# A change to a kernel

A Trainium2 kernel in raw Bass. Each change is traced through the code before it is run; then its result is given, and at the end why.

## The inputs

The reference program's inputs, by name, type and shape:

~~~text
L0_attn_x: float32 [4, 512, 256]
L0_attn_W_K: float32 [16, 128, 256]
L0_attn_W_Q: float32 [16, 128, 256]
L0_attn_W_V: float32 [16, 128, 256]
L0_attn_W_O: float32 [256, 2048]
L0_ffn_weight: float32 [256, 256]
L0_ffn_bias: float32 [256]
L1_attn_in_proj_w: float32 [256, 8512]
L1_attn_conv_w: float32 [4352, 4]
L1_attn_conv_b: float32 [4352]
L1_attn_dt_bias: float32 [64]
L1_attn_A_log: float32 [64]
L1_attn_D_param: float32 [64]
L1_attn_norm_w: float32 [4096]
L1_attn_out_proj_w: float32 [4096, 256]
L1_ffn_gate_w: float32 [704, 256]
L1_ffn_up_w: float32 [704, 256]
L1_ffn_down_w: float32 [256, 704]
L1_ffn_gate_s: float32 [704]
L1_ffn_up_s: float32 [704]
L1_ffn_down_s: float32 [256]
~~~

## The kernel

This version passes the check below. Parts that the changes do not touch are left out, as marked.

~~~python
from contextlib import ExitStack
import concourse.bass as bass
from concourse import mybir
F32 = mybir.dt.float32
BF16 = mybir.dt.bfloat16
F32R = mybir.dt.float32r
ALU = mybir.AluOpType
ACT = mybir.ActivationFunctionType
AX_X = mybir.AxisListType.X
P = 128
EPS = 1e-5
TAPS = 4
def two_layers(nc, x, wqkv, wo_t, w0, b0, w_pair, w_out, w_bc, w_dt, conv_par, dt_bias, a_log,
               d_col, norm_col, gate_t, up_t, down_t, gate_s, up_s, down_s, out):
    NB, S, D = x.shape
    NH = wqkv.shape[0]
    NT = S // P
    KT = D // P
    NPAIR = w_pair.shape[0]
    MH = dt_bias.shape[0]
    HD = P // 2
    F = gate_t.shape[2]
    FT = -(-F // P)
# ... lines 24 to 30 stand in the diff
    FEEDS = [(a, c) for a in range(NT) for c in range(a + 1, NT)]
    with ExitStack() as ctx:
        def sb(name, shape, dt=F32):
            return ctx.enter_context(nc.sbuf_tensor(name, shape, dt))
        def sem(name):
            return ctx.enter_context(nc.semaphore(name))
        bank = [ctx.enter_context(nc.psum_tensor(f"bank{i}", [P, 512], F32)) for i in range(8)]
        ident = sb("ident", [P, P])
        ident_bf = sb("ident_bf", [P, P], BF16)
        causal_bf = sb("causal_bf", [P, P], BF16)
        upto = sb("upto", [P, P])
        after = sb("after", [P, P])
        ones = sb("ones", [P, P])
        minus_half = sb("minus_half", [P, NT])
        wo_sb = sb("wo_sb", [P, NH, D])
        w0_sb = sb("w0_sb", [P, KT, D])
        w0_abs = sb("w0_abs", [P, KT])
        w0_sign = sb("w0_sign", [P, KT, D])
        w0_t = sb("w0_t", [P, KT, D])
        b0_bc = sb("b0_bc", [P, D])
        wbc_sb = sb("wbc_sb", [P, KT, 2 * P])
        wdt_sb = sb("wdt_sb", [P, KT, MH])
        conv_sb = sb("conv_sb", [P, NPAIR + 2, TAPS + 1])
        dtb_bc = sb("dtb_bc", [P, MH])
        exp_a = sb("exp_a", [P, MH])
        d_sb = sb("d_sb", [P, NPAIR])
# ... lines 57 to 59 left out
        dw_sb = sb("dw_sb", [P, FT, D])
        gs_sb = sb("gs_sb", [P, FT])
        us_sb = sb("us_sb", [P, FT])
        ds_bc = sb("ds_bc", [P, D])
        x_sb = sb("x_sb", [P, NT, D])
        xn = sb("xn", [P, NT, D])
        xn_t = sb("xn_t", [P, KT, W])
# ... lines 67 to 74 left out
        raw_out = sb("raw_out", [P, 2, D])
        wo_r = sb("wo_r", [P, 2, 2, D], F32R)
        xn_r = sb("xn_r", [P, 2, KT, W], F32R)
# ... lines 78 to 81 left out
        shared = sb("shared", [P, NH * W])
        z_t = shared[:].rearrange("p (h w) -> p h w", h=NH)
        n_mix, n_xw, n_ffn = 4 * NT * P, len(FEEDS) * P, FT * W
        mix = shared[:, 0:n_mix].rearrange("p (a h w) -> p a h w", a=2, h=2)
        x_w = shared[:, n_mix:n_mix + n_xw].rearrange("p (f q) -> p f q", f=len(FEEDS))
        f_hid = shared[:, n_mix + n_xw:n_mix + n_xw + n_ffn].rearrange("p (f w) -> p f w", f=FT)
        f_at = n_mix + n_xw + n_ffn
        f_half = shared[:, f_at:f_at + 2 * W].rearrange("p (a w) -> p a w", a=2)
        f_th = shared[:, f_at + 2 * W:f_at + 4 * W].rearrange("p (a w) -> p a w", a=2)
        x2 = sb("x2", [P, NT, D])
        place = sb("place", [P, 11 * W])
        prob = place[:, 0:2 * NP].rearrange("p (a n) -> p a n", a=2)
# ... lines 94 to 100 stand in the diff
        v_r = place_r[:, 4 * W:8 * W].rearrange("p (a i t e) -> p a i t e", a=2, i=2, t=NT)
        prob_r = place_r[:, 8 * W:8 * W + 2 * NP].rearrange("p (i n) -> p i n", i=2)
        hid_r = place_r[:, 0:4 * W].rearrange("p (a i w) -> p a i w", a=2, i=2)
        conv_acc = sb("conv_acc", [P, W])
        conv_th = sb("conv_th", [P, W])
        gate_th = sb("gate_th", [P, W])
        b_t = sb("b_t", [P, W])
        c_t = sb("c_t", [P, W])
        b_sb = sb("b_sb", [P, NT, P])
        cb = sb("cb", [P, NT, P])
# ... lines 111 to 121 stand in the diff
        sumsq = sb("sumsq", [P, W])
        ms_eps = sb("ms_eps", [P, NT])
        rms = sb("rms", [P, NT])
        f_silu = place[:, 4 * W:5 * W]
        res = xn
        y_out = x2
        s_loads = sem("loads")
        s_consts = sem("consts")
        s_x_in = sem("x_in")
        s_stored = sem("stored")
# ... lines 132 to 151 left out
        s_exp_done = sem("exp_done")
# ... lines 153 to 170 left out
        s_da_ready = sem("da_ready")
# ... lines 172 to 176 left out
        s_conv_tanh = sem("conv_tanh")
        s_conv_silu = sem("conv_silu")
# ... lines 179 to 188 left out
        s_mix_exp1 = sem("mix_exp1")
        s_mix_ready = sem("mix_ready")
# ... lines 191 to 194 left out
        s_state_ev = sem("state_ev")
        s_grow_ev = sem("grow_ev")
        s_off_done = sem("off_done")
        s_off_scaled = sem("off_scaled")
        s_skip_done = sem("skip_done")
        s_diag_done = sem("diag_done")
        s_y_ready = sem("y_ready")
        s_hid_ready = sem("hid_ready")
        s_squared = sem("squared")
# ... lines 204 to 220 left out
        s_w_ready = sem("w_ready")
# ... lines 222 to 224 left out
        s_q_hi = sem("q_hi")
        s_k_hi = sem("k_hi")
        s_v_hi = sem("v_hi")
        s_pt_a_hi = sem("pt_a_hi")
        s_pt_b_hi = sem("pt_b_hi")
# ... lines 230 to 242 stand in the diff
        s_hid_hi = sem("hid_hi")
        s_hid_split = sem("hid_split")
        s_w_in0 = sem("w_in0")
        s_w_in1 = sem("w_in1")
        s_out_in0 = sem("out_in0")
# ... lines 248 to 262 stand in the diff
                (wo_sb[:], wo_t), (w0_sb[:], w0), (b0_bc[:], b0.unsqueeze(0).to_broadcast([P, D])),
                (wbc_sb[:], w_bc), (wdt_sb[:], w_dt), (conv_sb[:], conv_par),
                (dtb_bc[:], dt_bias.unsqueeze(0).to_broadcast([P, MH])),
                (exp_a[:], a_log.unsqueeze(0).to_broadcast([P, MH])),
                (d_sb[:], d_col), (norm_sb[:], norm_col), (gw_sb[:], gate_t), (uw_sb[:], up_t),
# ... lines 268 to 270 left out
                (ds_bc[:], down_s.unsqueeze(0).to_broadcast([P, D])),
            ]
            assert len(resident) == N_LOADS
            for dst, src in resident:
                sp.dma_start(dst, src).then_inc(s_loads, 16)
            with sp.Fori(0, NB) as b:
                sp.wait_ge(s_x2_done, b + 1)
                sp.dma_start(x_sb[:], x[bass.ds(b, 1), :, :].rearrange("b (t p) d -> p (b t) d", p=P)).then_inc(s_x_in, 16)
                with sp.Fori(0, NH // 2) as i:
                    for par in range(2):
                        sp.wait_ge(s_w_ready, b * SLOTS + i * 2 + par + 1)
                        sp.dma_start(raw[:, par, :], wqkv[bass.ds(i * 2 + par, 1), :, :].rearrange("h p w -> p (h w)")).then_inc(w_in[par], 16)
                with sp.Fori(0, NPAIR // 2) as i:
                    for par in range(2):
                        sp.wait_ge(s_w_ready, b * SLOTS + NH + i * 2 + par + 1)
                        sp.dma_start(raw[:, par, 0:2 * D], w_pair[bass.ds(i * 2 + par, 1), :, :].rearrange("h p w -> p (h w)")).then_inc(w_in[par], 16)
                        sp.wait_ge(s_out_ready, b * NPAIR + i * 2 + par + 1)
                        sp.dma_start(raw_out[:, par, :], w_out[bass.ds(i * 2 + par, 1), :, :].rearrange("h p d -> p (h d)")).then_inc(out_in[par], 16)
                sp.wait_ge(s_y_done, b + 2)
                sp.dma_start(out[bass.ds(b, 1), :, :].rearrange("b (t p) d -> p (b t) d", p=P), y_out[:]).then_inc(s_stored, 16)
            sp.wait_ge(s_stored, 16 * NB + 16)
        @block.gpsimd
        def _(pool):
            for free, n in POOL_CREDITS:
                pool.sem_inc(free, n)
            pool.memset(ident[:], 0.0).then_inc(s_consts, 1)
            pool.memset(upto[:], 1.0).then_inc(s_consts, 1)
            pool.memset(after[:], 1.0).then_inc(s_consts, 1)
            pool.memset(ones[:], 1.0).then_inc(s_consts, 1)
            pool.memset(causal_bf[:], 0.0).then_inc(s_consts, 1)
# ... lines 301 to 308 stand in the diff
            pool.affine_select(out=upto[:], in_=upto[:], compare_op=ALU.is_ge, fill=0.0, base=0,
                               pattern=[[1, P]], channel_multiplier=-1)
            pool.affine_select(out=after[:], in_=after[:], compare_op=ALU.is_ge, fill=0.0, base=-1,
                               pattern=[[-1, P]], channel_multiplier=1)
            pool.affine_select(out=causal_bf[:], in_=causal_bf[:], compare_op=ALU.is_ge, fill=-1e10, base=0,
                               pattern=[[-1, P]], channel_multiplier=1).then_inc(s_consts, 1)
# ... lines 315 to 317 left out
            def split_low(slot, par, width):
                pool.wait_ge(s_w_hi, slot + 1)
                pool.tensor_tensor(w_r_flat[par][1][:, 0:width], raw[:, par, 0:width],
                                   w_r_flat[par][0][:, 0:width].bitcast(F32), ALU.subtract).then_inc(s_w_ready, 1)
            def weigh_x(b, n, par):
# ... lines 323 to 326 left out
                for a in range(NT - 1):
                    k = NT - 1 - a
                    o = x_w[:, at:at + k, :].rearrange("p k (h q) -> p k h q", h=2)
                    i0 = x_dt[:, par, a, :].rearrange("p (h q) -> p h q", h=2).unsqueeze(1).to_broadcast([P, k, 2, HD])
                    i1 = dec[:, at:at + k, bass.ds(n * 2, 2)].unsqueeze(3).to_broadcast([P, k, 2, HD])
# ... lines 332 to 337 stand in the diff
                pool.wait_ge(s_summed, N + b + 1)
                pool.tensor_tensor(sumsq[:], sumsq[:], square, ALU.add).then_inc(s_summed, 1)
            with pool.Fori(0, NB) as b:
                rstd_of(b * 2)
                split_low(b * SLOTS, 0, 3 * D)
                split_low(b * SLOTS + 1, 1, 3 * D)
                pool.wait_ge(s_ln_xn, b * 2 + 1)
                pool.wait_ge(s_loads, 16 * N_LOADS)
                pool.tensor_tensor(x_sb[:], x_sb[:], b0_bc[:].unsqueeze(1).to_broadcast([P, NT, D]), ALU.add).then_inc(s_x_bias, 1)
                with pool.Fori(1, NH // 2) as i:
                    for par in range(2):
                        split_low(b * SLOTS + i * 2 + par, par, 3 * D)
# ... lines 350 to 364 stand in the diff
                    for par in range(2):
# ... lines 366 to 371 stand in the diff
        @block.tensor
        def _(pe):
            for free, n in PE_CREDITS:
                pe.sem_inc(free, n)
            mm = pe.matmul
            def mm3(out, w, m, start, stop, **kw):
                for i, (a, b) in enumerate(((0, 1), (1, 0), (0, 0))):
                    ins = mm(out, lhsT=w(a), rhs=m(b), start=(start and i == 0), stop=(stop and i == 2), **kw)
                return ins
            pe.wait_ge(s_consts, NCONST)
            pe.wait_ge(s_setup_dve, 3)
            for o in range(KT):
                for k in range(KT):
                    ins = pe.transpose(bank[0][:, k * D + o * P:k * D + (o + 1) * P], w0_sb[:, o, k * P:(k + 1) * P], ident[:])
            ins.then_inc(s_setup_pe, 1)
            pe.wait_ge(s_setup_dve, 4)
            def turn_norm(k):
                pe.wait_ge(s_ln_xn, k + 1)
                for d in range(KT):
                    for t in range(NT):
                        ins = pe.transpose(bank[d][:, t * P:(t + 1) * P], xn[:, t, d * P:(d + 1) * P], ident[:])
# ... lines 393 to 400 left out
            def project_qk(b, h, par):
                N = b * NH + h
                pe.wait_ge(s_w_ready, b * SLOTS + h + 3)
# ... lines 404 to 415 left out
            def score(b, h, par):
# ... lines 417 to 419 left out
                pe.wait_ge(s_exp_done, N + 1)
# ... lines 421 to 425 left out
            def turn_probs(b, h, par):
# ... lines 427 to 429 left out
                for q in range(NT):
                    ins = pe.transpose(bank[5][:, q * P:(q + 1) * P], prob[:, par, P_AT[q]:P_AT[q] + P], ident[:])
                ins.then_inc(s_turned_a, 1)
                pe.wait_ge(s_pt_b, N + 1)
                for k, q in ((1, 1), (1, 2), (1, 3), (3, 3)):
                    at = PT_AT[k] - PT_AT[1] + (q - k) * P
                    ins = pe.transpose(bank[6][:, at:at + P], prob[:, par, P_AT[q] + k * P:P_AT[q] + (k + 1) * P], ident[:])
                ins.then_inc(s_turned_b, 1)
                pe.wait_ge(s_z_ev, N + 1)
                for q in (2, 3):
                    ins = pe.transpose(bank[7][:, (q - 2) * P:(q - 1) * P], prob[:, par, P_AT[q] + 2 * P:P_AT[q] + 3 * P], ident[:])
                ins.then_inc(s_turned_c, 1)
            def weigh_values(b, h, par):
# ... lines 443 to 447 left out
                for k in range(NT):
                    ins = mm3(bank[7][:, k * P:W], lambda i: v_r[:, par, i, k, :], lambda i: prob_r[:, i, PT_AT[k]:PT_AT[k] + W - k * P],
                              k == 0, True, skip_group_check=True)
                ins.then_inc(s_z_done, 1)
            def out_tile(banks, t):
                return bank[banks[t // 2]][:, (t % 2) * D:(t % 2 + 1) * D]
            def attention_out(b):
                pe.wait_ge(s_z_ev, (b + 1) * NH + 1)
                for t in range(NT):
                    for h in range(NH):
                        mm(out_tile((0, 1), t), lhsT=z_t[:, h, t * P:(t + 1) * P], rhs=wo_sb[:, h, :],
                           start=(h == 0), stop=False)
                    for k in range(KT):
                        ins = mm(out_tile((0, 1), t), lhsT=xn_t[:, k, t * P:(t + 1) * P], rhs=w0_t[:, k, :],
                                 start=False, stop=(k == KT - 1))
                ins.then_inc(s_attn_out, 1)
            def mamba_start(b):
                for i in range(2):
                    for k in range(KT):
                        ins = mm(bank[i][:], lhsT=wbc_sb[:, k, i * P:(i + 1) * P], rhs=xn_t[:, k, :], start=(k == 0), stop=(k == KT - 1))
                    ins.then_inc(s_bc_done, 1)
                for t in range(NT):
                    for k in range(KT):
                        ins = mm(bank[2][:, t * MH:(t + 1) * MH], lhsT=xn_t[:, k, t * P:(t + 1) * P], rhs=wdt_sb[:, k, :],
                                 start=(k == 0), stop=(k == KT - 1))
                ins.then_inc(s_dt_done, 1)
# ... lines 474 to 485 stand in the diff
                    ins = pe.transpose(bank[4][:, t * P:(t + 1) * P], b_t[:, t * P:(t + 1) * P], ident[:])
                ins.then_inc(s_b_turned, 1)
                for t in range(NT):
                    ins = mm(bank[3][:, t * P:(t + 1) * P], lhsT=b_t[:, t * P:(t + 1) * P], rhs=c_t[:, t * P:(t + 1) * P],
                             start=True, stop=True)
                ins.then_inc(s_cb_done, 1)
                pe.wait_ge(s_cum_ev, b + 1)
                for t in range(NT):
                    ins = pe.transpose(bank[7][:, t * MH:(t + 1) * MH], cum[:, t * P:(t + 1) * P], ident[0:MH, 0:MH])
                ins.then_inc(s_cum_turned, 1)
            def project_pair(b, n, par):
                N = b * NPAIR + n
                pe.wait_ge(s_w_ready, b * SLOTS + NH + n + 3)
                pe.wait_ge(s_gate_ready, N + 1)
# ... lines 500 to 512 stand in the diff
                for h, done in ((0, s_cum0_done), (1, s_cum1_done)):
                    mm(bank[3 + h][:].rearrange("p (t i) -> p t i", t=NT), lhsT=causal_bf[:],
                       rhs=ident_bf[:].unsqueeze(1).to_broadcast([P, NT, P]), start=False, stop=True,
                       skip_group_check=True).then_inc(done, 1)
# ... lines 517 to 523 stand in the diff
            def make_states(b, n, par):
                N = b * NPAIR + n
                pe.wait_ge(s_xw_ready, N + 1)
                for c in range(1, NT):
                    into = [i for i, f in enumerate(FEEDS) if f[1] == c]
                    for i in into:
                        ins = mm(bank[2][:, (c - 1) * P:c * P], lhsT=b_sb[:, FEEDS[i][0], :], rhs=x_w[:, i, :],
                                 start=(i == into[0]), stop=(i == into[-1]))
# ... lines 532 to 541 stand in the diff
                pe.wait_ge(s_mix_ready, N + 1)
                pe.wait_ge(s_xdt_ready, N + 1)
                pe.wait_ge(s_y_ready, N + 1)
                for c in range(NT):
                    for h in range(2):
                        ins = mm(bank[5][h * HD:(h + 1) * HD, c * P:(c + 1) * P], lhsT=x_dt[:, par, c, h * HD:(h + 1) * HD],
                                 rhs=mix[:, par, h, c * P:(c + 1) * P], start=True, stop=True)
                ins.then_inc(s_diag_done, 1)
            def project_out(b, n, par, first, last):
                N = b * NPAIR + n
                pe.wait_ge(s_hid_split, N + 2)
                pe.wait_ge(s_out_ready, N + 3)
                for t in range(NT):
                    ins = mm3(out_tile((6, 7), t), lambda i: hid_r[:, par, i, t * P:(t + 1) * P], lambda i: wo_r[:, par, i, :],
                              first and t % 2 == 0, last, skip_group_check=True)
                ins.then_inc(s_projected, 1)
            def ffn(b):
                for f in range(FT):
# ... lines 560 to 564 left out
                    for k in range(KT):
                        ins = mm(bank[o][0:m, :], lhsT=gw_sb[:, k, f * P:f * P + m], rhs=xn_t[:, k, :], start=(k == 0), stop=(k == KT - 1))
                    ins.then_inc(s_ffn_gate, 1)
                    for k in range(KT):
                        ins = mm(bank[o + 1][0:m, :], lhsT=uw_sb[:, k, f * P:f * P + m], rhs=xn_t[:, k, :], start=(k == 0), stop=(k == KT - 1))
                    ins.then_inc(s_ffn_up, 1)
            def ffn_down(b):
                pe.wait_ge(s_ffn_hid, (b + 1) * FT + 1)
                for t in range(NT):
                    for f in range(FT):
                        m = P if f < FT - 1 else FR
                        ins = mm(out_tile((4, 5), t), lhsT=f_hid[0:m, f, t * P:(t + 1) * P], rhs=dw_sb[0:m, f, :],
                                 start=(f == 0), stop=(f == FT - 1))
                ins.then_inc(s_ffn_out, 1)
            with pe.Fori(0, NB) as b:
# ... lines 580 to 584 left out
                def head(h, par, more):
                    if more:
                        project_qk(b, h + 1, 1 - par)
                    turn_probs(b, h, par)
                    if more:
# ... lines 590 to 596 left out
                head(NH - 1, 1, False)
                attention_out(b)
                turn_norm(b * 2 + 1)
                mamba_start(b)
                pe.wait_ge(s_cb_ev, b + 1)
                pe.wait_ge(s_b_ev, b + 1)
# ... lines 603 to 618 stand in the diff
                pair(1, 1, True, second=True)
                with pe.Fori(1, NPAIR // 2 - 1) as i:
                    for par in range(2):
                        pair(i * 2 + par, par, True)
                pair(NPAIR - 2, 0, True)
                pair(NPAIR - 1, 1, False)
                project_out(b, NPAIR - 1, 1, False, True)
                pe.wait_ge(s_summed, (b + 1) * (NPAIR + 1))
                for t in range(NT):
                    ins = mm(bank[4][:, t:t + 1], lhsT=sumsq[:, t * P:(t + 1) * P], rhs=ones[:, 0:1], start=True, stop=True)
# ... lines 629 to 633 left out
        def _(act):
            for free, n in ACT_CREDITS:
                act.sem_inc(free, n)
            A = act.activation
            act.wait_ge(s_loads, 16 * N_LOADS)
            A(exp_a[:], exp_a[:], ACT.Exp).then_inc(s_setup_act, 1)
            def copy_out(dst, src, done):
                A(dst, src, ACT.Copy).then_inc(done, 1)
            def high_out(dst, src, ready, count, done):
                act.wait_ge(ready, count)
                A(dst, src, ACT.Copy).then_inc(done, 1)
# ... lines 645 to 650 left out
            def w_high(slot, par, width):
                act.wait_ge(w_in[par], (slot - par + 2) * 8)
                act.wait_ge(s_w_used, slot + 1)
                A(w_r_flat[par][0][:, 0:width], raw[:, par, 0:width], ACT.Copy).then_inc(s_w_hi, 1)
            def exps(b, h, par):
                N = b * NH + h
                act.wait_ge(s_bias_done, N + 1)
                for q, bk, at in ((3, 2, 0), (2, 3, 0), (0, 3, 384), (1, 4, 0)):
                    w = (q + 1) * P
                    ins = A(prob[:, par, P_AT[q]:P_AT[q] + w], bank[bk][:, at:at + w], ACT.Exp,
                            bias=bias[:, par, q:q + 1], scale=SCALE, accum_out=total[:, par, q:q + 1])
                ins.then_inc(s_exp_done, 1)
# ... lines 663 to 668 left out
            def xn_high(k):
                act.wait_ge(s_ln_xnt, k + 1)
                act.wait_ge(s_xnt_half, k + 1)
                A(xn_r[:, 0, :, :], xn_t[:], ACT.Copy).then_inc(s_xn_hi, 1)
            def out_high(b, n, par):
# ... lines 674 to 676 left out
                A(wo_r[:, par, 0, :], raw_out[:, par, :], ACT.Copy, scale=norm_sb[:, bass.ds(n, 1)]).then_inc(s_out_hi, 1)
            def hid_high(b, n, par):
                N = b * NPAIR + n
                act.wait_ge(s_hid_ready, N + 2)
                act.wait_ge(s_projected, N + 1)
                A(hid_r[:, par, 0, :], hid, ACT.Copy).then_inc(s_hid_hi, 1)
                act.wait_ge(s_summed, N + b + 1)
                A(square, hid, ACT.Square).then_inc(s_squared, 1)
            def gate_tanh(b, n, par):
# ... lines 686 to 688 left out
                A(gate_th[:], bank[0][:], ACT.Tanh, scale=0.5).then_inc(s_gate_tanh, 1)
            def tap_now(k, ch, src):
                act.wait_ge(s_conv_silu, k + 1)
                A(conv_acc[:], src, ACT.Identity, bias=conv_sb[:, ch, TAPS:TAPS + 1],
                  scale=conv_sb[:, ch, TAPS - 1:TAPS]).then_inc(s_tap0, 1)
            def conv_tanh(k):
                act.wait_ge(s_taps_done, k + 1)
                A(conv_th[:], conv_acc[:], ACT.Tanh).then_inc(s_conv_tanh, 1)
            def pair_conv_start(b, n):
                act.wait_ge(s_w_used, b * SLOTS + NH + n + 3)
                tap_now(b * (NPAIR + 2) + 2 + n, n if isinstance(n, int) else bass.ds(n, 1), bank[1][:])
            act.wait_ge(s_setup_dve, 5)
            with act.Fori(0, NB) as b:
                act.wait_ge(s_ln_turned, b * 2 + 1)
                copy_out(xn_t[:, 0, :], bank[0][:], s_xnt_half)
                xn_high(b * 2)
                w_high(b * SLOTS, 0, 3 * D)
                w_high(b * SLOTS + 1, 1, 3 * D)
# ... lines 707 to 709 left out
                def head(h, par, more, ahead):
                    if more:
                        qk_high(b, h + 1)
                    probs_high(b, h)
                    if more:
                        v_high(b, h + 1, 1 - par)
                        if ahead:
                            w_high(b * SLOTS + h + 2, par, 3 * D)
# ... lines 718 to 724 left out
                copy_out(xn_t[:, 0, :], bank[0][:], s_xnt_half)
                xn_high(b * 2 + 1)
                K = b * (NPAIR + 2)
                act.wait_ge(s_bc_done, b * 2 + 1)
                tap_now(K, NPAIR, bank[0][:])
                conv_tanh(K)
                act.wait_ge(s_bc_done, b * 2 + 2)
                tap_now(K + 1, NPAIR + 1, bank[1][:])
                conv_tanh(K + 1)
                act.wait_ge(s_dt_absed, b + 1)
                A(dt_sb[:], dt_tmp[:], ACT.Exp, scale=-1.0).then_inc(s_dt_exp, 1)
                act.wait_ge(s_dt_exp, b + 1)
# ... lines 737 to 748 stand in the diff
                copy_out(b_sb[:].rearrange("p t n -> p (t n)"), bank[4][:], s_b_ev)
# ... lines 750 to 781 stand in the diff
                    for par in range(2):
                        pair(i * 2 + par, par, True, True)
                pair(NPAIR - 2, 0, True, False)
                pair(NPAIR - 1, 1, False, False)
                hid_high(b, NPAIR - 1, 1)
                for f in range(FT):
# ... lines 788 to 793 left out
                    A(f_half[0:m, f % 2, :], bank[o][0:m, :], ACT.Copy, scale=gs_sb[0:m, f:f + 1]).then_inc(s_ffn_scaled, 1)
                    A(f_th[0:m, f % 2, :], bank[o][0:m, :], ACT.Tanh, scale=gs_sb[0:m, f:f + 1]).then_inc(s_ffn_tanh, 1)
        @block.vector
        def _(dve):
            for free, n in DVE_CREDITS:
                dve.sem_inc(free, n)
            stt = dve.scalar_tensor_tensor
            tt = dve.tensor_tensor
            ts = dve.tensor_scalar
            dve.wait_ge(s_loads, 16 * N_LOADS)
            dve.tensor_reduce(w0_abs[:], w0_sb[:], AX_X, ALU.add, apply_absolute_value=True).then_inc(s_setup_dve, 1)
            ts(w0_sign[:], w0_sb[:], 0.0, 2.0, ALU.is_ge, ALU.mult).then_inc(s_setup_dve, 1)
            dve.wait_ge(s_setup_dve, 2)
            ts(w0_sign[:], w0_sign[:], -1.0, 1.0 / D, ALU.add, ALU.mult).then_inc(s_setup_sign, 1)
            dve.wait_ge(s_setup_sign, 1)
            for o in range(KT):
                ins = stt(out=w0_t[:, o, :], in0=w0_sign[:, o, :], scalar=w0_abs[:, o:o + 1], in1=w0_sb[:, o, :], op0=ALU.mult, op1=ALU.subtract)
            ins.then_inc(s_setup_sign, 1)
            dve.wait_ge(s_setup_sign, 2)
            tt(w0_sb[:], w0_t[:], w0_sb[:], ALU.add).then_inc(s_setup_dve, 1)
            dve.wait_ge(s_setup_pe, 1)
            dve.tensor_copy(w0_t[:].rearrange("p k d -> p (k d)"), bank[0][:]).then_inc(s_setup_dve, 1)
            ts(conv_sb[:], conv_sb[:], 0.5, None, ALU.mult)
            ts(gs_sb[:], gs_sb[:], 0.5, None, ALU.mult)
            tt(dw_sb[:, 0:FT - 1, :], dw_sb[:, 0:FT - 1, :], ds_bc[:].unsqueeze(1).to_broadcast([P, FT - 1, D]), ALU.mult)
            tt(dw_sb[0:FR, FT - 1, :], dw_sb[0:FR, FT - 1, :], ds_bc[0:FR, :], ALU.mult).then_inc(s_setup_dve, 1)
            dve.wait_ge(s_setup_dve, 5)
            def low_of(dst, src, high, ready, count, done):
                dve.wait_ge(ready, count)
                tt(dst, src, high.bitcast(F32), ALU.subtract).then_inc(done, 1)
            def layernorm(k, src):
# ... lines 825 to 833 left out
                ts(var_eps[:], meanvar[:, :, 1:2].rearrange("p t o -> p (t o)"), EPS, None, ALU.add).then_inc(s_ln_var, 1)
# ... lines 835 to 852 left out
            def maxima(b, h, par):
# ... lines 854 to 860 left out
                ts(bias[:, par, :], neg_max[:, par, :], SCALE, None, ALU.mult).then_inc(s_bias_done, 1)
            def normalise(b, h, par):
                N = b * NH + h
                dve.wait_ge(s_exp_done, N + 2)
# ... lines 865 to 870 left out
            def pair_gate(b, n, par):
                N = b * NPAIR + n
                dve.wait_ge(s_gate_tanh, N + 1)
                stt(out=gate[:, par, :], in0=gate_th[:], scalar=1.0, in1=bank[0][:], op0=ALU.add, op1=ALU.mult).then_inc(s_gate_ready, 1)
            def conv_taps(k, ch, src):
                dve.wait_ge(s_tap0, k + 1)
                for back, done in ((1, s_tap1), (2, s_tap2), (3, s_taps_done)):
                    if back > 1:
                        dve.wait_ge((s_tap1, s_tap2)[back - 2], k + 1)
                    stt(out=conv_acc[:, back:W], in0=src[:, 0:W - back], scalar=conv_sb[:, ch, TAPS - 1 - back:TAPS - back],
                        in1=conv_acc[:, back:W], op0=ALU.mult, op1=ALU.add).then_inc(done, 1)
            def conv_end(k, dst):
                dve.wait_ge(s_conv_tanh, k + 1)
                stt(out=dst, in0=conv_th[:], scalar=1.0, in1=conv_acc[:], op0=ALU.add, op1=ALU.mult).then_inc(s_conv_silu, 1)
            def wide(t):
                return t[:].rearrange("p t h -> p (t h)")
            with dve.Fori(0, NB) as b:
# ... lines 888 to 893 left out
                def head(h, par, more):
                    N = b * NH + h
                    if more:
                        qk_low(b, h + 1)
                    probs_low(b, h)
                    if more:
# ... lines 900 to 902 left out
                    dst = z_t[:, h, :] if isinstance(h, int) else z_t[:, bass.ds(h, 1), :].rearrange("p h w -> p (h w)")
                    dve.tensor_copy(dst, bank[7][:]).then_inc(s_z_ev, 1)
                    if more:
# ... lines 906 to 913 left out
                dve.wait_ge(s_stored, b * 16 + 16)
                for i in range(2):
                    ins = tt(x2[:, 2 * i:2 * i + 2, :].rearrange("p t d -> p (t d)"), bank[i][:],
                             x_sb[:, 2 * i:2 * i + 2, :].rearrange("p t d -> p (t d)"), ALU.add)
# ... lines 918 to 920 left out
                K = b * (NPAIR + 2)
                dve.wait_ge(s_dt_done, b + 1)
                tt(dt_raw[:], bank[2][:, 0:NT * MH].rearrange("p (t h) -> p t h", t=NT),
                   dtb_bc[:].unsqueeze(1).to_broadcast([P, NT, MH]), ALU.add).then_inc(s_dt_biased, 1)
                dve.wait_ge(s_dt_biased, b + 1)
                stt(out=wide(dt_tmp), in0=wide(dt_raw), scalar=-1.0, in1=wide(dt_raw), op0=ALU.mult, op1=ALU.max).then_inc(s_dt_absed, 1)
                conv_taps(K, NPAIR, bank[0])
                conv_end(K, b_t[:])
                conv_taps(K + 1, NPAIR + 1, bank[1])
                conv_end(K + 1, c_t[:])
# ... lines 931 to 945 stand in the diff
                dve.tensor_copy(cb[:].rearrange("p t i -> p (t i)"), bank[3][:]).then_inc(s_cb_ev, 1)
                dve.wait_ge(s_cb_ev, b + 1)
# ... lines 948 to 961 stand in the diff
                    tt(x_dt[:, par, :, :].rearrange("p t (h q) -> p t h q", h=2),
# ... lines 963 to 1000 stand in the diff
                    m = P if f < FT - 1 else FR
                    o = (f % 2) * 2
                    N = b * FT + f
                    dve.wait_ge(s_ffn_tanh, N + 1)
                    dve.wait_ge(s_ffn_hid, N + 1)
                    stt(out=f_silu[0:m, :], in0=f_th[0:m, f % 2, :], scalar=1.0, in1=f_half[0:m, f % 2, :], op0=ALU.add, op1=ALU.mult).then_inc(s_ffn_silu, 1)
                    dve.wait_ge(s_ffn_silu, N + 1)
                    dve.wait_ge(s_ffn_up, N + 1)
                    stt(out=f_hid[0:m, f, :], in0=bank[o + 1][0:m, :], scalar=us_sb[0:m, f:f + 1], in1=f_silu[0:m, :], op0=ALU.mult, op1=ALU.mult).then_inc(s_ffn_hid, 1)
                dve.wait_ge(s_ffn_out, b + 1)
                for i in range(2):
                    ins = tt(res[:, 2 * i:2 * i + 2, :].rearrange("p t d -> p (t d)"), bank[4 + i][:],
                             x2[:, 2 * i:2 * i + 2, :].rearrange("p t d -> p (t d)"), ALU.add)
# ... lines 1014 to 1017 left out
                for t in range(NT):
                    ins = stt(out=y_out[:, t, :], in0=bank[6 + t // 2][:, (t % 2) * D:(t % 2 + 1) * D], scalar=rms[:, t:t + 1],
                              in1=res[:, t, :], op0=ALU.mult, op1=ALU.add)
                ins.then_inc(s_y_done, 1)
def kernel(**inputs):
# ... lines 1023 to 1028 left out
    NH, DH, D = a["L0_attn_W_Q"].shape
    qkv = np.stack([a[f"L0_attn_W_{c}"] for c in "QKV"])
    qkv = qkv.reshape(3, NH, DH, D // P, P).transpose(1, 4, 0, 3, 2)
# ... lines 1032 to 1034 left out
    both = np.stack([w_in[:, 0:inner], w_in[:, inner:2 * inner]])
    both = both.reshape(2, D // P, P, pairs, P).transpose(3, 2, 0, 1, 4)
# ... lines 1037 to 1044 left out
    arrays = {
        "x": a["L0_attn_x"],
        "wqkv": qkv.reshape(NH, P, -1),
        "wo_t": a["L0_attn_W_O"].T.reshape(NH, DH, D).transpose(1, 0, 2),
# ... lines 1049 to 1075 left out
~~~

## The check

Each version is built for the chip and then run in the instruction-level simulator with its race detector on. The run must end, and the outputs must be finite and agree with the reference within bounds. A version can fail by a data race, a semaphore race, a deadlock, NaN or inf, wrong values, a read of memory that it has not written, or a refusal by the build. The simulator fills memory that was never written with NaN and refuses most reads of bytes that still belong to an earlier tile.

## Change 1, to the kernel above

~~~diff
--- before.py
+++ after.py
@@ -24,7 +24,7 @@
     FR = F - (FT - 1) * P
     SCALE = float(P) ** -0.5
     W = NT * P
-    assert W == 512 and D == 256 and NH % 2 == 0 and NPAIR % 2 == 0 and NT == 4
+    assert 2 * MH == P and W == 512 and D == 256 and NH % 2 == 0 and NPAIR % 2 == 0 and NT == 4
     P_AT = {3: 0, 2: 512, 0: 896, 1: 1024}
     PT_AT = {0: 0, 1: 512, 3: 896, 2: 1024}
     NP = 1280
@@ -94,7 +94,8 @@
         xs = place[:, 0:2 * W].rearrange("p (a w) -> p a w", a=2)
         gate = place[:, 2 * W:4 * W].rearrange("p (a w) -> p a w", a=2)
         x_dt = place[:, 4 * W:6 * W].rearrange("p (a t q) -> p a t q", a=2, t=NT)
-        hid, grow, y_x, y_all, square = (place[:, (6 + i) * W:(7 + i) * W] for i in range(5))
+        hid, y, square = (place[:, i * W:(i + 1) * W] for i in (6, 9, 10))
+        grow = place[:, 7 * W:9 * W].rearrange("p (a w) -> p a w", a=2)
         place_r = sb("place_r", [P, 8 * W + 2 * NP], F32R)
         q_r = place_r[:, 0:2 * W].rearrange("p (i w) -> p i w", i=2)
         k_r = place_r[:, 2 * W:4 * W].rearrange("p (i w) -> p i w", i=2)
@@ -111,11 +112,11 @@
         dt_raw = sb("dt_raw", [P, NT, MH])
         dt_tmp = sb("dt_tmp", [P, NT, MH])
         dt_sb = sb("dt_sb", [P, NT, MH])
-        da = sb("da", [P, NT, MH])
+        da = sb("da", [P, NT, 2, MH])
         dec = sb("dec", [P, len(FEEDS), MH])
-        cum = place[0:MH, 8 * W:9 * W]
-        cum_rest = place[0:MH, 9 * W:11 * W].rearrange("h (a w) -> h a w", a=2)
-        cum_bf = sb("cum_bf", [P, 3, W], BF16)
+        cum = place[0:MH, 9 * W:10 * W]
+        cum_r = sb("cum_r", [2 * MH, W], F32R)
+        pick = sb("pick", [P, 2, 2], F32R)
         cum_neg = sb("cum_neg", [P, NT, MH])
         state = sb("state", [P, NT - 1, P])
         y_in = sb("y_in", [P, W])
@@ -230,13 +231,11 @@
         s_pt_c_hi = sem("pt_c_hi")
         s_cum_done = sem("cum_done")
         s_cum_ev = sem("cum_ev")
-        s_cum_p1 = sem("cum_p1")
-        s_cum_r1 = sem("cum_r1")
-        s_cum_p2 = sem("cum_p2")
-        s_cum_r2 = sem("cum_r2")
-        s_cum_p3 = sem("cum_p3")
+        s_cum_hi = sem("cum_hi")
+        s_cum_split = sem("cum_split")
         s_cum_turned = sem("cum_turned")
         s_cum_neg_ready = sem("cum_neg_ready")
+        s_pick_ready = sem("pick_ready")
         s_cum_spread = sem("cum_spread")
         s_cum0_done = sem("cum0_done")
         s_cum1_done = sem("cum1_done")
@@ -248,15 +247,15 @@
         s_out_in1 = sem("out_in1")
         w_in, out_in = (s_w_in0, s_w_in1), (s_out_in0, s_out_in1)
         PE_CREDITS = ((s_z_done, 1), (s_state_done, 1), (s_off_done, 1), (s_projected, 2), (s_ss_done, 1), (s_w_used, 2))
-        ACT_CREDITS = ((s_exp_done, 1), (s_state_ev, 1))
+        ACT_CREDITS = ((s_exp_done, 1), (s_state_ev, 1), (s_mix_exp1, 1))
         DVE_CREDITS = ((s_k_ev, 1), (s_v_ev, 1), (s_pt_a, 1), (s_pt_b, 1), (s_z_ev, 1), (s_x2_done, 1), (s_gate_ready, 1),
-                       (s_conv_silu, 1), (s_off_scaled, 1), (s_y_ready, 1), (s_hid_ready, 1), (s_hid_split, 1),
+                       (s_conv_silu, 1), (s_off_scaled, 1), (s_y_ready, 1), (s_hid_ready, 1),
                        (s_ffn_hid, 1), (s_y_done, 1), (s_out_ready, 2))
-        POOL_CREDITS = ((s_squared, 1), (s_w_ready, 2), (s_stored, 16))
+        POOL_CREDITS = ((s_hid_split, 1), (s_squared, 1), (s_w_ready, 2), (s_stored, 16))
         SLOTS = NH + NPAIR
         block = ctx.enter_context(nc.Block())
         N_LOADS = 17
-        NCONST = 10
+        NCONST = 9
         @block.sync
         def _(sp):
             resident = [
@@ -301,8 +300,7 @@
             pool.memset(minus_half[:], -0.5).then_inc(s_consts, 1)
             pool.memset(ident_bf[:], 0.0).then_inc(s_consts, 1)
             pool.memset(y_in[:, 0:P], 0.0).then_inc(s_consts, 1)
-            pool.memset(cum_bf[:], 0.0).then_inc(s_consts, 1)
-            pool.wait_ge(s_consts, 9)
+            pool.wait_ge(s_consts, 8)
             for t in (ident, ident_bf):
                 pool.affine_select(out=t[:], in_=t[:], compare_op=ALU.not_equal, fill=1.0, base=0,
                                    pattern=[[-1, P]], channel_multiplier=1)
@@ -332,6 +330,12 @@
                     ins = pool.tensor_tensor(o, i0, i1, ALU.mult)
                     at += k
                 ins.then_inc(s_xw_ready, 1)
+            def pick_heads(b, n, par):
+                pool.tensor_tensor(pick[:, par, :], ident[:, bass.ds(n * 2, 2)], ident[:, bass.ds(n * 2 + MH, 2)],
+                                   ALU.add).then_inc(s_pick_ready, 1)
+            def hid_low(b, n, par):
+                pool.wait_ge(s_hid_hi, b * NPAIR + n + 1)
+                pool.tensor_tensor(hid_r[:, par, 1, :], hid, hid_r[:, par, 0, :].bitcast(F32), ALU.subtract).then_inc(s_hid_split, 1)
             def add_squares(b, n):
                 N = b * NPAIR + n
                 pool.wait_ge(s_squared, N + 2)
@@ -350,15 +354,20 @@
                 pool.wait_ge(s_ss_done, b + 1)
                 rstd_of(b * 2 + 1)
                 pool.memset(sumsq[:], 0.0).then_inc(s_summed, 1)
+                pick_heads(b, 0, 0)
+                pick_heads(b, 1, 1)
                 pool.wait_ge(s_dec_ready, b + 1)
                 split_low(b * SLOTS + NH, 0, 2 * D)
                 split_low(b * SLOTS + NH + 1, 1, 2 * D)
                 def pair(n, par, more, first=False):
                     weigh_x(b, n, par)
                     if more:
+                        pick_heads(b, n + 2, par)
+                    if not first:
+                        hid_low(b, n - 1, 1 - par)
+                        add_squares(b, n - 1)
+                    if more:
                         split_low(b * SLOTS + NH + n + 2, par, 2 * D)
-                    if not first:
-                        add_squares(b, n - 1)
                 pair(0, 0, True, first=True)
                 pair(1, 1, True)
                 with pool.Fori(1, NPAIR // 2 - 1) as i:
@@ -366,6 +375,7 @@
                         pair(i * 2 + par, par, True)
                 pair(NPAIR - 2, 0, False)
                 pair(NPAIR - 1, 1, False)
+                hid_low(b, NPAIR - 1, 1)
                 add_squares(b, NPAIR - 1)
                 pool.wait_ge(s_ms_ready, b + 1)
                 pool.tensor_tensor(rms[:], ms_eps[:], minus_half[:], ALU.pow).then_inc(s_rms_ready, 1)
@@ -474,12 +484,13 @@
                 pe.wait_ge(s_da_ready, b + 1)
                 for i, (a, c) in enumerate(FEEDS):
                     o = bank[5][:, i * MH:(i + 1) * MH]
-                    ins = mm(o, lhsT=after[:], rhs=da[:, a, :], start=True, stop=(c == a + 1))
+                    ins = mm(o, lhsT=after[:], rhs=da[:, a, 0, :], start=True, stop=(c == a + 1))
                     for m in range(a + 1, c):
-                        ins = mm(o, lhsT=ones[:], rhs=da[:, m, :], start=False, stop=(m == c - 1))
+                        ins = mm(o, lhsT=ones[:], rhs=da[:, m, 0, :], start=False, stop=(m == c - 1))
                 ins.then_inc(s_dec_done, 1)
                 for t in range(NT):
-                    ins = mm(bank[6][0:MH, t * P:(t + 1) * P], lhsT=da[:, t, :], rhs=upto[:], start=True, stop=True)
+                    ins = mm(bank[6][:, t * P:(t + 1) * P], lhsT=da[:, t, :, :].rearrange("p a h -> p (a h)"), rhs=upto[:],
+                             start=True, stop=True)
                 ins.then_inc(s_cum_done, 1)
                 pe.wait_ge(s_conv_silu, b * (NPAIR + 2) + 3)
                 for t in range(NT):
@@ -500,13 +511,13 @@
                 project(bank[0][:], par, 0).then_inc(s_gate_done, 1)
                 pe.wait_ge(s_taps_done, N + b * 2 + 2)
                 project(bank[1][:], par, 1).then_inc(s_w_used, 1)
-            def spread_cum(b, n):
-                N = b * NPAIR + n
-                pe.wait_ge(s_off_scaled, N + 1)
+            def spread_cum(b, n, par):
+                N = b * NPAIR + n
+                pe.wait_ge(s_pick_ready, N + 1)
+                pe.wait_ge(s_mix_exp1, N + 1)
                 for h in range(2):
-                    pick = ident_bf[:, bass.ds(n * 2 + h, 1)].to_broadcast([P, P])
-                    for i in range(3):
-                        ins = mm(bank[3 + h][:], lhsT=pick, rhs=cum_bf[:, i, :], start=(i == 0), stop=(i == 2))
+                    ins = mm(bank[3 + h][:], lhsT=pick[:, par, h:h + 1].to_broadcast([P, P]), rhs=cum_r[:],
+                             start=True, stop=True)
                 ins.then_inc(s_cum_spread, 1)
             def mask_cum(b, n):
                 pe.wait_ge(s_grow_ev, b * NPAIR + n + 1)
@@ -517,7 +528,7 @@
             def turn_x(b, n, par):
                 N = b * NPAIR + n
                 pe.wait_ge(s_conv_silu, N + b * 2 + 4)
-                pe.wait_ge(s_state_ev, N + 1)
+                pe.wait_ge(s_off_scaled, N + 1)
                 for t in range(NT):
                     ins = pe.transpose(bank[2][:, t * P:(t + 1) * P], xs[:, par, t * P:(t + 1) * P], ident[:])
                 ins.then_inc(s_x_turned, 1)
@@ -532,10 +543,9 @@
                 ins.then_inc(s_state_done, 1)
             def off_block(b, n, par):
                 N = b * NPAIR + n
-                pe.wait_ge(s_mix_exp1, N + 1)
                 pe.wait_ge(s_state_ev, N + 2)
                 for c in range(1, NT):
-                    ins = mm(bank[4][:, (c - 1) * P:c * P], lhsT=state[:, c - 1, :], rhs=c_t[:, c * P:(c + 1) * P], start=True, stop=True)
+                    ins = mm(bank[2][:, (c - 1) * P:c * P], lhsT=state[:, c - 1, :], rhs=c_t[:, c * P:(c + 1) * P], start=True, stop=True)
                 ins.then_inc(s_off_done, 1)
             def in_block(b, n, par):
                 N = b * NPAIR + n
@@ -603,16 +613,18 @@
                 pe.wait_ge(s_dec_ready, b + 1)
                 project_pair(b, 0, 0)
                 pe.wait_ge(s_cum_neg_ready, b + 1)
-                pe.wait_ge(s_cum_p3, b + 1)
+                pe.wait_ge(s_cum_split, b + 1)
+                spread_cum(b, 0, 0)
+                mask_cum(b, 0)
                 def pair(n, par, more, first=False, second=False):
-                    spread_cum(b, n)
                     turn_x(b, n, par)
-                    mask_cum(b, n)
-                    if more:
+                    if more:
+                        spread_cum(b, n + 1, 1 - par)
                         project_pair(b, n + 1, 1 - par)
+                        mask_cum(b, n + 1)
                     make_states(b, n, par)
+                    in_block(b, n, par)
                     off_block(b, n, par)
-                    in_block(b, n, par)
                     if not first:
                         project_out(b, n - 1, 1 - par, second, False)
                 pair(0, 0, True, first=True)
@@ -737,12 +749,8 @@
                 A(dt_tmp[:], dt_sb[:], ACT.Ln, bias=1.0).then_inc(s_dt_ln, 1)
                 act.wait_ge(s_dec_done, b + 1)
                 A(dec[:].rearrange("p f h -> p (f h)"), bank[5][:, 0:len(FEEDS) * MH], ACT.Exp).then_inc(s_dec_ready, 1)
-                act.wait_ge(s_cum_ev, b + 1)
-                A(cum_bf[0:MH, 0, :], cum[:], ACT.Copy).then_inc(s_cum_p1, 1)
-                act.wait_ge(s_cum_r1, b + 1)
-                A(cum_bf[0:MH, 1, :], cum_rest[:, 0, :], ACT.Copy).then_inc(s_cum_p2, 1)
-                act.wait_ge(s_cum_r2, b + 1)
-                A(cum_bf[0:MH, 2, :], cum_rest[:, 1, :], ACT.Copy).then_inc(s_cum_p3, 1)
+                act.wait_ge(s_cum_done, b + 1)
+                copy_out(cum_r[:], bank[6][:], s_cum_hi)
                 w_high(b * SLOTS + NH, 0, 2 * D)
                 w_high(b * SLOTS + NH + 1, 1, 2 * D)
                 act.wait_ge(s_b_turned, b + 1)
@@ -750,32 +758,39 @@
                 gate_tanh(b, 0, 0)
                 pair_conv_start(b, 0)
                 conv_tanh(K + 2)
-                def pair(n, par, more, ahead, first=False):
+                def decays(n, par):
                     N = b * NPAIR + n
                     act.wait_ge(s_cum_spread, N + 1)
-                    act.wait_ge(s_off_scaled, N + 1)
                     for h in range(2):
-                        ins = A(grow[h * HD:(h + 1) * HD, 0:W - P], bank[3 + h][h * HD:(h + 1) * HD, P:W], ACT.Exp)
+                        ins = A(grow[h * HD:(h + 1) * HD, par, 0:W - P], bank[3 + h][h * HD:(h + 1) * HD, P:W], ACT.Exp)
                     ins.then_inc(s_grow_ev, 1)
+                def mixes(n, par):
+                    N = b * NPAIR + n
                     for h, ready, done in ((0, s_cum0_done, s_mix_exp0), (1, s_cum1_done, s_mix_exp1)):
                         act.wait_ge(ready, N + 1)
                         for c in range(NT):
                             ins = A(mix[:, par, h, c * P:(c + 1) * P], bank[3 + h][:, c * P:(c + 1) * P], ACT.Exp,
                                     bias=cum_neg[:, c, bass.ds(n * 2 + h, 1)])
                         ins.then_inc(done, 1)
-                    if more:
+                decays(0, 0)
+                mixes(0, 0)
+                def pair(n, par, more, ahead, first=False):
+                    N = b * NPAIR + n
+                    if more:
+                        decays(n + 1, 1 - par)
                         gate_tanh(b, n + 1, 1 - par)
                         pair_conv_start(b, n + 1)
-                    if not first:
-                        hid_high(b, n - 1, 1 - par)
                     act.wait_ge(s_state_done, N + 2)
                     act.wait_ge(s_off_done, N + 1)
                     copy_out(state[:].rearrange("p c q -> p (c q)"), bank[2][:, 0:W - P], s_state_ev)
+                    if not first:
+                        hid_high(b, n - 1, 1 - par)
+                    if more:
+                        conv_tanh(K + n + 3)
+                        mixes(n + 1, 1 - par)
                     if ahead:
                         w_high(b * SLOTS + NH + n + 2, par, 2 * D)
                     out_high(b, n, par)
-                    if more:
-                        conv_tanh(K + n + 3)
                 pair(0, 0, True, True, first=True)
                 pair(1, 1, True, True)
                 with act.Fori(1, NPAIR // 2 - 1) as i:
@@ -931,15 +946,13 @@
                 dve.wait_ge(s_dt_ln, b + 1)
                 stt(out=wide(dt_sb), in0=wide(dt_raw), scalar=0.0, in1=wide(dt_tmp), op0=ALU.max, op1=ALU.add).then_inc(s_dt_ready, 1)
                 dve.wait_ge(s_dt_ready, b + 1)
-                stt(out=da[:], in0=dt_sb[:], scalar=-1.0, in1=exp_a[:].unsqueeze(1).to_broadcast([P, NT, MH]),
-                    op0=ALU.mult, op1=ALU.mult).then_inc(s_da_ready, 1)
-                dve.wait_ge(s_cum_done, b + 1)
-                dve.tensor_copy(cum[:], bank[6][0:MH, :]).then_inc(s_cum_ev, 1)
-                dve.wait_ge(s_cum_p1, b + 1)
-                tt(cum_rest[:, 0, :], cum[:], cum_bf[0:MH, 0, :], ALU.subtract).then_inc(s_cum_r1, 1)
-                dve.wait_ge(s_cum_p2, b + 1)
-                dve.wait_ge(s_cum_r1, b + 1)
-                tt(cum_rest[:, 1, :], cum_rest[:, 0, :], cum_bf[0:MH, 1, :], ALU.subtract).then_inc(s_cum_r2, 1)
+                for i in range(2):
+                    ins = stt(out=da[:, :, i, :], in0=dt_sb[:], scalar=-1.0, in1=exp_a[:].unsqueeze(1).to_broadcast([P, NT, MH]),
+                              op0=ALU.mult, op1=ALU.mult)
+                ins.then_inc(s_da_ready, 1)
+                dve.wait_ge(s_cum_hi, b + 1)
+                dve.tensor_copy(cum, bank[6][0:MH, :]).then_inc(s_cum_ev, 1)
+                low_of(cum_r[MH:P, :], bank[6][MH:P, :], cum_r[MH:P, :], s_cum_hi, b + 1, s_cum_split)
                 dve.wait_ge(s_cum_turned, b + 1)
                 ts(wide(cum_neg), bank[7][:, 0:NT * MH], -1.0, None, ALU.mult).then_inc(s_cum_neg_ready, 1)
                 dve.wait_ge(s_cb_done, b + 1)
@@ -948,14 +961,13 @@
                 pair_gate(b, 0, 0)
                 conv_taps(K + 2, 0, bank[1])
                 conv_end(K + 2, xs[:, 0, :])
-                def hid_low(n, par):
-                    N = b * NPAIR + n
-                    low_of(hid_r[:, par, 1, :], hid, hid_r[:, par, 0, :], s_hid_hi, N + 1, s_hid_split)
                 def out_low(n, par):
                     dve.wait_ge(s_out_hi, b * NPAIR + n + 1)
                     stt(out=wo_r[:, par, 1, :], in0=raw_out[:, par, :], scalar=norm_sb[:, bass.ds(n, 1)],
                         in1=wo_r[:, par, 0, :].bitcast(F32), op0=ALU.mult, op1=ALU.subtract).then_inc(s_out_ready, 1)
-                def pair(n, par, more, first=False):
+                def mixed(n, par, h):
+                    return tt(mix[:, par, h, :], mix[:, par, h, :], cb[:].rearrange("p t i -> p (t i)"), ALU.mult)
+                def pair(n, par, more):
                     N = b * NPAIR + n
                     dve.wait_ge(s_hid_ready, N + 1)
                     dve.wait_ge(s_x_turned, N + 1)
@@ -963,38 +975,35 @@
                        bank[2][:].rearrange("p (t h q) -> p t h q", t=NT, h=2),
                        dt_sb[:, :, bass.ds(n * 2, 2)].unsqueeze(3).to_broadcast([P, NT, 2, HD]), ALU.mult).then_inc(s_xdt_ready, 1)
                     dve.wait_ge(s_mix_exp0, N + 1)
-                    tt(mix[:, par, 0, :], mix[:, par, 0, :], cb[:].rearrange("p t i -> p (t i)"), ALU.mult)
-                    dve.wait_ge(s_mix_exp1, N + 1)
-                    tt(mix[:, par, 1, :], mix[:, par, 1, :], cb[:].rearrange("p t i -> p (t i)"), ALU.mult).then_inc(s_mix_ready, 1)
-                    if not first:
-                        hid_low(n - 1, 1 - par)
+                    mixed(n, par, 0)
+                    dve.wait_ge(s_mix_exp1, N + 2)
+                    mixed(n, par, 1).then_inc(s_mix_ready, 1)
                     if more:
                         pair_gate(b, n + 1, 1 - par)
                         conv_taps(K + n + 3, n + 1 if isinstance(n, int) else bass.ds(n + 1, 1), bank[1])
                     dve.wait_ge(s_off_done, N + 2)
                     dve.wait_ge(s_grow_ev, N + 1)
-                    tt(y_in[:, P:W], bank[4][:, 0:W - P], grow[:, 0:W - P], ALU.mult).then_inc(s_off_scaled, 1)
-                    out_low(n, par)
+                    tt(y_in[:, P:W], bank[2][:, 0:W - P], grow[:, par, 0:W - P], ALU.mult).then_inc(s_off_scaled, 1)
                     if more:
                         conv_end(K + n + 3, xs[:, 1 - par, :])
                     dve.wait_ge(s_off_scaled, N + 2)
-                    stt(out=y_x, in0=xs[:, par, :], scalar=d_sb[:, n:n + 1] if isinstance(n, int) else d_sb[:, bass.ds(n, 1)],
+                    stt(out=y, in0=xs[:, par, :], scalar=d_sb[:, n:n + 1] if isinstance(n, int) else d_sb[:, bass.ds(n, 1)],
                         in1=y_in[:], op0=ALU.mult, op1=ALU.add).then_inc(s_skip_done, 1)
+                    out_low(n, par)
                     dve.wait_ge(s_diag_done, N + 1)
                     dve.wait_ge(s_skip_done, N + 1)
-                    tt(y_all, bank[5][:], y_x, ALU.add).then_inc(s_y_ready, 1)
+                    tt(y, bank[5][:], y, ALU.add).then_inc(s_y_ready, 1)
                     dve.wait_ge(s_y_ready, N + 2)
                     dve.wait_ge(s_squared, N + 1)
                     dve.wait_ge(s_hid_split, N + 1)
-                    tt(hid, y_all, gate[:, par, :], ALU.mult).then_inc(s_hid_ready, 1)
-                pair(0, 0, True, first=True)
+                    tt(hid, y, gate[:, par, :], ALU.mult).then_inc(s_hid_ready, 1)
+                pair(0, 0, True)
                 pair(1, 1, True)
                 with dve.Fori(1, NPAIR // 2 - 1) as i:
                     for par in range(2):
                         pair(i * 2 + par, par, True)
                 pair(NPAIR - 2, 0, True)
                 pair(NPAIR - 1, 1, False)
-                hid_low(NPAIR - 1, 1)
                 dve.wait_ge(s_ss_done, b + 2)
                 ts(ms_eps[:], bank[4][:, 0:NT], 1.0 / (NPAIR * P), 4 * EPS, ALU.mult, ALU.add).then_inc(s_ms_ready, 1)
                 for f in range(FT):
~~~

### Trace

1. The hunks in diff order.
- Assert: `2 * MH == P`, so MH = 64.
- `place` views: hid at 6W, `grow` at 7W..9W in two halves, one `y` at 9W, `square` at 10W.
- `da` gains a copy axis; `cum` moves to 9W; `cum_bf` and `cum_rest` go; `cum_r` [128, 512] F32R and `pick` [128, 2, 2] F32R arrive.
- Semaphores: five cum split names go; `s_cum_hi`, `s_cum_split`, `s_pick_ready` arrive.
- Credits: `s_mix_exp1` gains one on ACT; `s_hid_split` moves to Pool; NCONST becomes 9.
- Pool: the `cum_bf` memset goes; `pick_heads` and `hid_low` arrive; squares move before the split.
- PE: cum matmul of 128 rows; `spread_cum` by F32R; bank 2 takes the off block; `turn_x` waits `s_off_scaled`; pairs are reordered one ahead.
- ACT: one cum copy; `decays` and `mixes` run one pair ahead.
- DVE: two `da` writes, cum split, `y` in place, no `hid_low`.

2. Constants. Memsets with an increment are ident, upto, after, ones, causal_bf, minus_half, ident_bf, y_in: 8, matching `pool.wait_ge(s_consts, 8)`. The increment on the causal select makes 9 = NCONST.

3. Cum arithmetic. `da[:, t, :, :]` flattened gives 128 stationary columns, so bank 6 rows 0..63 and 64..127 both hold the cumulative sums. `copy_out(cum_r[:], bank[6][:], s_cum_hi)` rounds all rows; `low_of(cum_r[MH:P, :], ...)` replaces rows 64..127 by the remainder, element by element in place. Column h of `pick` has ones at rows 2n+h and 64+2n+h, so the product is high plus low of that head. For the last n = MH/2-1 = 31 the slice is columns 126..127, inside ident. Values agree with the old three-term sum up to F32R rounding of a small remainder.

4. Do bank 6's two readers collide? ACT reads after `s_cum_done`; DVE waits `s_cum_hi` before its copy and its subtract. PE rewrites bank 6 only in `project_out`, far behind `s_cum_split`, which PE waited for. The subtract has one PSUM input, allowed on VectorE, and both inputs start at partition 64. The PE's wait on `s_cum_split` also covers ACT's high rows through DVE's wait.

5. Is `cum` overwritten by `y` at 9W too early? PE's transposes end in `s_cum_turned`, which DVE waits for before `cum_neg`; the first `y` write is later on DVE. The next batch's `cum` write follows the old `y` reads: they ended in `s_hid_ready`, on which ACT's `hid_high` and everything after it depend.

6. New operands of Pool. `pick` reads ident, which Pool's own `affine_select` wrote. `pool.wait_ge(s_ss_done, b + 1)` lies between, behind PE's NCONST wait. Pool touches SBUF only; its F32R output is like `split_low`. Both operands of the spread matmul are F32R, K = 128, N = 512, one bank.

7. Is `pick[par]` rewritten while PE reads it? `pick_heads(b, n+2, par)` follows `weigh_x(n)`, whose waiting lines are partly left out. `weigh_x` consumes `x_dt(n)`, which follows `s_x_turned(n)`; `turn_x(n)` is behind `spread_cum(n)` on PE, and the skill states MATMULs complete in program order. Counts: two at batch start and n+2 for n up to NPAIR-3, so NPAIR per batch; `spread_cum` waits N+1 with no credit. This matches.

8. Banks 3 and 4. `spread_cum(n+1)` waits `s_mix_exp1` ≥ N+2: with one credit, `mixes(n)` is complete, and exp0 precedes exp1 on ACT. `mask_cum(n+1)` waits `s_grow_ev` ≥ N+2, after both reads of `decays`. Its `start=False` matmul adds, because the spread set the bits. For pair 0, value 1 comes from the credit, while `s_cb_ev` and `s_b_ev` already freed the banks. Closed.

9. Bank 2 now serves turn, states and off. Trip n: `turn_x` waits `s_off_scaled` ≥ N+1 (credit 1, so pair n-1's read is over). DVE reads for `x_dt`; Pool's `s_xw_ready` follows it, so `make_states` may write. ACT copies and signals `s_state_ev` N+2; `off_block` waits exactly that. DVE waits `s_off_done` N+2. Pair 0 gets 1 from credit, and the dt read preceded. Each reader is separated from the next writer.

10. `grow[1-par]` for n+1 overwrites pair n-1's half. `decays` waits only `s_cum_spread`. Is DVE's read ordered? That spread is issued after `turn_x(n)` waited `s_off_scaled` N+1, which is pair n-1's multiply. Ordered transitively. At a batch start, n = 1 uses the half of pair NPAIR-1, and `turn_x(0)` waits b·NPAIR+1: closed.

11. `mix[1-par]` for n+1 overwrites what `in_block(n-1)` read. ACT waits `s_off_done` ≥ N+1 before `mixes(n+1)`; that is pair n-1's off block, now issued after `in_block(n-1)`. So after the reordering of `in_block` and `off_block` that wait covers `in_block(n-1)`; ACT's wait on `s_cum_spread` in `decays(n+1)` covers it too, whichever of the two comes first. DVE uses `s_mix_exp0` N+1 and `s_mix_exp1` N+2, correct with the credit.

12. `hid` and `hid_r`. Pool's `hid_low` waits `s_hid_hi` N+1, which lies after `hid_ready` and `s_projected`, so its target half is free. DVE's next `hid` waits `s_squared` and `s_hid_split` N+1, each with one credit: pair N-1's readers done. `project_out` waits `s_hid_split` N+2. Only Pool now increments that semaphore. The last pair has its own `hid_low` after the loop.

13. Does a cycle arise? Batch start: PE stops in `mask_cum(0)` for ACT's `decays(0)`; ACT gets there after `conv_tanh(K+2)`, which needs DVE taps from `project_pair(0)`, already issued. Middle trip n: PE turns x (conv n and off n-1 belong to the previous trip), spreads n+1 (`mixes(n)` ran in ACT's trip n-1), projects n+1 (split n+1 in Pool's trip n-1). ACT runs decays n+1, releasing the mask, then gate and tap. DVE does x_dt, both mixes, gate and taps; Pool weighs; PE makes states and runs `in_block`; ACT copies the state; PE runs off. ACT `hid_high(n-1)` needs `hid(n-1)`, already required by x_dt. Pool `hid_low(n-1)` follows `weigh_x(n)`, already satisfied.

14. The tail of trip n: ACT's `conv_tanh(n+1)` releases DVE's `conv_end`; `mixes(n+1)` needs only the mask, issued before the states. `w_high(n+2)` needs pair n's projection and a load behind `out_low(n-1)`. `out_high(n)` then releases `out_low(n)` (its own waits are left out). DVE's y needs `s_diag_done`, from before off. Last trip: `more` false skips spread, decays, mixes and taps on all engines together. No cycle shows.

15. `y` in place: the skip write follows pair n-1's `hid` read, guarded by `s_hid_ready` N+1; the add waits `s_skip_done` N+1. `conv_end` moves ahead of the y step but writes `xs[1-par]`, whose readers, `turn_x(n-1)` and the skip of n-1, are done. `da`'s two writes share one increment on the later of two FIFO operations. SBUF growth is -3072 + 2048 + 1024 plus the small `pick`, so it is skipped.

16. Weighing: no fault was met. The riskiest access is `decays(n+1)` writing `grow` with no wait of its own on DVE; `pe.wait_ge(s_off_scaled, N + 1)` in `turn_x`, ahead of the spread, closes it. Remaining doubt sits in left-out waits and F32R rules. The forecast is a pass.

Verdict before the run: it passes the check (chance of passing: 85 in 100).

### Result

The version passed the check.

## Why change 1 passed

A near version failed with a data race:

~~~text
PsumBankConflict: PSUM bank conflict (core 0): Activation READ(bank6) and the earlier DVE READ(bank6) both use PSUM bank 6, partitions 0-31, and nothing orders them: the earlier instruction is DVE instruction #331 and engine Activation is only synchronized with DVE instructions through #330.
Prior Instruction I-2736 : DVE TensorCopy wait:S[cum_done]>=R[DVE_tmp_2420] out=[dt.float32@place_set+4608:[[5632, 64], [1, 512]]] in=[dt.float32@bank6_set:[[512, 64], [1, 512]]]  update:S[cum_ev]++1
[cut]
~~~

From that version to this one:

~~~diff
--- before.py
+++ after.py
@@ -951,5 +951,5 @@
                               op0=ALU.mult, op1=ALU.mult)
                 ins.then_inc(s_da_ready, 1)
-                dve.wait_ge(s_cum_done, b + 1)
+                dve.wait_ge(s_cum_hi, b + 1)
                 dve.tensor_copy(cum, bank[6][0:MH, :]).then_inc(s_cum_ev, 1)
                 low_of(cum_r[MH:P, :], bank[6][MH:P, :], cum_r[MH:P, :], s_cum_hi, b + 1, s_cum_split)
~~~

The easiest place to break is the pair of reads of bank 6. PE puts the cumulative sums on all 128 rows of `bank[6]`. ACT reads them in `copy_out(cum_r[:], bank[6][:], s_cum_hi)` after `act.wait_ge(s_cum_done, b + 1)`. DVE reads the same bank in `dve.tensor_copy(cum, bank[6][0:MH, :])`.

The near version let DVE start on `dve.wait_ge(s_cum_done, b + 1)`. Both engines were then released by the same event, with nothing between them. Its message names exactly this pair: an Activation READ of bank 6 and DVE instruction #331, the TensorCopy that waits on `cum_done`, on partitions 0-31.

Here the line is `dve.wait_ge(s_cum_hi, b + 1)`. ACT's copy posts `s_cum_hi`, so the copy is over before either DVE read begins. The following `low_of` already waited on `s_cum_hi`, so the copy was the only unguarded read.

The rule is in the message and in the Trainium skill's page "PSUM — Partial Sum Buffer": two engines on one bank and quadrant conflict, reads against reads included. By that page the near version could raise an error on a chip; that was not run. The simulator's pass settles nothing about the chip.

The trace in hindsight. The forecast was right. Step 4 decided it: it found DVE's wait on `s_cum_hi` before its copy and its subtract, the one line that the near version lacks.

Step 4 is false in "PE rewrites bank 6 only in `project_out`": `turn_probs` also transposes into `bank[6]`, and the next batch's cum matmul writes it. After these reads, both next run in the following batch, behind `s_cum_split`.

Step 6 is false in "behind PE's NCONST wait": `PE_CREDITS` gives `s_ss_done` one before that wait, and at b = 0 the wait needs only 1. The order comes through `split_low`'s `s_w_hi`, ACT's `s_setup_dve` 5 and `s_setup_pe`.

Step 15 is false in "`conv_end` moves ahead of the y step": `conv_end` stood ahead of that step before the change too, and it is `out_low(n, par)` that moved behind the skip. The ordering argument that follows about `xs[1-par]` still holds.

Steps 7 and 14 rested partly on left-out waits. The result settles the doubts about those waits and the F32R operands for the build and simulator.

To carry over. To carry over is unchanged in kind: when a change gives one PSUM bank and quadrant a second reading engine, check that one reader is ordered behind the other's completion, for example by a wait on its completion semaphore, directly or through other engines' waits; a shared wait on the producer alone leaves the two reads unordered.
